# A change to a kernel

A Trainium2 kernel in Tile for eight cores. Each change is traced through the code before it is run; then its result is given, and at the end why.

## The inputs

From the reference program:

~~~python
kernel_name = 'mk_conv_attn_hybrid_d2_conv_nchw384_r2_262ab9'
~~~

The reference program's inputs, by name, type and shape, before any split over the cores:

~~~text
x: bfloat16 [32, 192, 32, 32]
L0_conv_w_qkv: bfloat16 [576, 192]
L0_conv_b_qkv: bfloat16 [576]
L0_conv_temperature: bfloat16 [8, 1, 1]
L0_conv_w_proj: bfloat16 [192, 192]
L0_conv_b_proj: bfloat16 [192]
L1_attn_Wq: bfloat16 [192, 192]
L1_attn_Wk: bfloat16 [192, 192]
L1_attn_Wv: bfloat16 [192, 192]
L1_ffn_W1: bfloat16 [768, 192]
L1_ffn_b1: bfloat16 [768]
L1_ffn_W2: bfloat16 [192, 768]
L1_ffn_b2: bfloat16 [192]
~~~

## The kernel

This version passes the check below. Lines that stand in the diff are not repeated here, as marked.

~~~python
import concourse.bass as bass
import concourse.tile as tile
from concourse import mybir
BF = mybir.dt.bfloat16
F32 = mybir.dt.float32
AF = mybir.ActivationFunctionType
OP = mybir.AluOpType
AX = mybir.AxisListType
ROUNDS = 4
N = 1024
SCALE = 192.0 ** -0.5
QB, QEPS = 128.0, 1e-5
def input_shard_spec():
    return {}
def kernel(tc, ins, outs):
    nc = tc.nc
    out = outs[0]
    from contextlib import ExitStack
    with ExitStack() as es:
        const = es.enter_context(tc.sbuf_pool(name="const", bufs=1))
        setup_cm = tc.sbuf_pool(name="setup", bufs=1)
        setup = setup_cm.__enter__()
        psg = es.enter_context(tc.psum_pool(name="psg", bufs=3))
        pss = es.enter_context(tc.psum_pool(name="pss", bufs=2))
        pso = es.enter_context(tc.psum_pool(name="pso", bufs=1))
        def ps_tile(shape, dt=F32):
            return psg.tile(shape, dt, name="ps", tag="ps")
        pid_sp = nc.sync.partition_id()
        pid_pl = nc.gpsimd.partition_id()
        x = ins["x"]
        xxb = [const.tile([97, 2, N], BF, name=f"xx{j}") for j in range(2)]
        xx = [xxb[j % 2] for j in range(ROUNDS)]
        def load_x(j):
            src = x[bass.ds(pid_sp + 8 * j, 1), :, :, :].rearrange("b (k p) h w -> p (b k) (h w)", p=96)
            nc.sync.dma_start(out=xx[j][0:96, :, :], in_=src)
        load_x(0)
        w_qkv = ins["L0_conv_w_qkv"]
        b_qkv = ins["L0_conv_b_qkv"]
        wnat = setup.tile([96, 4, 192], BF, name="wnat")
        nc.scalar.dma_start(out=wnat[:], in_=w_qkv[0:384, :].rearrange("(m p) c -> p m c", p=96))
        wqkT = const.tile([97, 2, 384], BF, name="wqkT")
        nc.scalar.dma_start(out=wqkT[96:97, 1, :], in_=b_qkv[0:384].unsqueeze(0))
        wv0 = const.tile([96, 2, 194], BF, name="wv0")
        nc.scalar.dma_start(out=wv0[:, :, 0:192], in_=w_qkv[384:576, :].rearrange("(m p) c -> p m c", p=96))
        nc.scalar.dma_start(out=wv0[:, :, 192:193], in_=b_qkv[384:576].rearrange("(m p) -> p m", p=96).unsqueeze(2))
        wpn = setup.tile([96, 2, 192], BF, name="wpn")
        nc.scalar.dma_start(out=wpn[:], in_=ins["L0_conv_w_proj"][:, :].rearrange("(m p) c -> p m c", p=96))
        temp = ins["L0_conv_temperature"]
        tempb = const.tile([96, 2], BF, name="tempb")
        for hd in range(8):
            nc.gpsimd.dma_start(
                out=tempb[24 * (hd % 4):24 * (hd % 4) + 24, hd // 4:hd // 4 + 1],
                in_=temp[hd, :, :].to_broadcast([24, 1]),
            )
# ... lines 55 to 73 stand in the diff
        identf = const.tile([128, 128], F32, name="identf")
        nc.gpsimd.affine_select(out=identf[:], in_=onesf[:], pattern=[[1, 128]], compare_op=OP.is_equal,
                                fill=0.0, base=0, channel_multiplier=-1)
        nc.vector.tensor_copy(out=ident[:], in_=identf[:])
        for j in range(2):
            nc.vector.memset(xx[j][96:97, 1, :], 1.0)
        xTb = [const.tile([128, 8, 194], BF, name=f"xTb{i}") for i in range(2)]
        Vb = [const.tile([128, 8, 6, 33], BF, name=f"Vb{i}") for i in range(2)]
# ... lines 82 to 87 stand in the diff
        nc.vector.memset(ones_row[:], 1.0)
        mhalf = const.tile([128, 8], F32, name="mhalf")
        nc.vector.memset(mhalf[:], -0.5)
        nc.gpsimd.memset(addI[:], 0.0)
        nc.gpsimd.affine_select(out=addI[0:96, 0, 0:96], in_=onesf[0:96, 0:96], pattern=[[1, 96]],
                                compare_op=OP.is_equal, fill=0.0, base=0, channel_multiplier=-1)
        nc.gpsimd.affine_select(out=addI[0:96, 1, 96:192], in_=onesf[0:96, 0:96], pattern=[[1, 96]],
                                compare_op=OP.is_equal, fill=0.0, base=0, channel_multiplier=-1)
        nc.vector.tensor_copy(out=addI[96:97, 1, :], in_=addrow[96:97, :])
        bmask = const.tile([96, 4, 24], F32, name="bmask")
        nc.gpsimd.memset(bmask[:], 0.0)
        nc.gpsimd.affine_select(out=bmask[:], in_=bmask[:], pattern=[[-24, 4], [0, 24]], compare_op=OP.is_ge,
                                fill=-30000.0, base=0, channel_multiplier=1)
        nc.gpsimd.affine_select(out=bmask[:], in_=bmask[:], pattern=[[24, 4], [0, 24]], compare_op=OP.is_ge,
                                fill=-30000.0, base=23, channel_multiplier=-1)
        for k in range(2):
            pw = ps_tile([96, 384], BF)
            for m in range(4):
                nc.tensor.transpose(pw[:, 96 * m:96 * m + 96], wnat[:, m, 96 * k:96 * k + 96], ident[0:96, 0:96])
            nc.vector.tensor_copy(out=wqkT[0:96, k, :], in_=pw[:])
        wpT = const.tile([96, 2, 192], BF, name="wpT")
        pw = ps_tile([96, 2, 192], BF)
        for k in range(2):
            for m in range(2):
                nc.tensor.transpose(pw[:, k, 96 * m:96 * m + 96], wpn[:, m, 96 * k:96 * k + 96], ident[0:96, 0:96])
        nc.vector.tensor_copy(out=wpT[:], in_=pw[:])
        grp = const.tile([128, 32], F32, name="grp")
        for g in range(6):
            nc.gpsimd.memset(grp[:, 6 * g:min(6 * g + 6, 32)], float(g))
        mygrp = const.tile([128, ROUNDS], F32, name="mygrp")
        vmask = const.tile([128, ROUNDS, 32], F32, name="vmask")
        valid = const.tile([128, ROUNDS], F32, name="valid")
        for j in range(ROUNDS):
            nc.gpsimd.tensor_copy(out=mygrp[:, j:j + 1], in_=grp[:, bass.ds(pid_pl + 8 * j, 1)])
            nc.vector.tensor_scalar(out=vmask[:, j, :], in0=grp[:], scalar1=mygrp[:, j:j + 1], scalar2=None,
                                    op0=OP.is_equal)
        nc.vector.tensor_scalar(out=valid[:], in0=mygrp[:], scalar1=5.0, scalar2=None, op0=OP.is_lt)
        def group_mean(wn, P, M, gs, nm):
            C = wn.shape[2]
            rows = setup.tile([P, M], F32, name=f"rows{nm}")
            nc.vector.tensor_reduce(out=rows[:], in_=wn[:], axis=AX.X, op=OP.add)
            ridx = setup.tile([P, M], F32, name=f"ridx{nm}")
            nc.gpsimd.iota(ridx[:], pattern=[[P, M]], base=0, channel_multiplier=1,
                           allow_small_or_imprecise_dtypes=True)
            ge = setup.tile([P, M, 6], F32, name=f"ge{nm}")
            for g in range(6):
                nc.vector.tensor_scalar(out=ge[:, :, g], in0=ridx[:], scalar1=float(gs * g) - 0.5, scalar2=None,
                                        op0=OP.is_gt)
            ind = setup.tile([P, M, 5], F32, name=f"ind{nm}")
            nc.vector.tensor_sub(out=ind[:], in0=ge[:, :, 0:5], in1=ge[:, :, 1:6])
            ok = setup.tile([P, M], F32, name=f"ok{nm}")
            nc.vector.tensor_scalar(out=ok[:], in0=ge[:, :, 5], scalar1=-1.0, scalar2=1.0, op0=OP.mult, op1=OP.add)
            iT = setup.tile([5, M * P], F32, name=f"iT{nm}")
            nc.gpsimd.iota(iT[:], pattern=[[1, M * P]], base=0, channel_multiplier=-gs,
                           allow_small_or_imprecise_dtypes=True)
            iT2 = setup.tile([5, M * P], F32, name=f"iT2{nm}")
            nc.vector.tensor_scalar(out=iT2[:], in0=iT[:], scalar1=-0.5, scalar2=None, op0=OP.is_gt)
            nc.vector.scalar_tensor_tensor(out=iT2[:], in0=iT[:], scalar=float(gs) - 0.5, in1=iT2[:],
                                           op0=OP.is_lt, op1=OP.mult)
            pg = ps_tile([5, 1])
            for m in range(M):
                nc.tensor.matmul(pg[:], lhsT=ind[:, m, :], rhs=rows[:, m:m + 1], start=(m == 0), stop=(m == M - 1))
            gm = setup.tile([5, 1], F32, name=f"gm{nm}")
            nc.vector.tensor_scalar(out=gm[:], in0=pg[:], scalar1=-1.0 / (gs * C), scalar2=None, op0=OP.mult)
            pm = ps_tile([P, M])
            for m in range(M):
                nc.tensor.matmul(pm[:, m:m + 1], lhsT=iT2[:, P * m:P * m + P], rhs=gm[:], start=True, stop=True)
            nmean = setup.tile([P, M], F32, name=f"nmean{nm}")
            nc.vector.tensor_copy(out=nmean[:], in_=pm[:])
            wb = setup.tile([P, M, C], BF, name=f"wb{nm}")
            for m in range(M):
# ... lines 159 to 165 stand in the diff
            for k in range(2):
# ... lines 167 to 173 stand in the diff
                for a in range(2):
                    nc.tensor.transpose(pw[:, 96 * a:96 * a + 96], wb2[:, a, 128 * m:128 * m + 128], ident[0:96, 0:96])
                nc.vector.tensor_copy(out=w2T[:, m, :], in_=pw[:])
        ffn_weights()
        setup_cm.__exit__(None, None, None)
# ... lines 179 to 198 stand in the diff
                p = ps_tile([128, 4, 256], BF)
                for q in range(4):
                    nt = 4 * hf + q
                    for k in range(2):
# ... lines 203 to 215 stand in the diff
                pT = ps_tile([97, 384])
                for k in range(2):
                    nc.tensor.matmul(pT[:], lhsT=gs[0:96 + k, k, 96 * a:96 * a + 97], rhs=wqkT[0:96 + k, k, :],
# ... lines 219 to 224 stand in the diff
                    nc.tensor.matmul(psq[:, blk:blk + 1], lhsT=pp[0:96 + k, k, 96 * blk:96 * blk + 96],
                                     rhs=ones_bf[0:96 + k, :], start=(k == 0), stop=(k == 1))
            sq = work.tile([96, 4], F32, name="sq")
            nc.vector.tensor_scalar(out=sq[:], in0=psq[:], scalar1=1e-24, scalar2=None, op0=OP.max)
            rn = work.tile([96, 4], F32, name="rn")
# ... lines 230 to 235 stand in the diff
                    nc.tensor.matmul(pS[:, b, :], lhsT=ts[0:96 + k, k, 192 + 96 * b:288 + 96 * b],
                                     rhs=wqkT[0:96 + k, k, 96 * b:96 * b + 96], start=(k == 0), stop=(k == 1))
            sT = work.tile([96, 2, 96], BF, name="sT")
# ... lines 239 to 244 stand in the diff
            z = work.tile([96, 2, 96], F32, name="z", bufs=1)
# ... lines 246 to 251 stand in the diff
            rsum = work.tile([96, 2], F32, name="rsum")
            for b in range(2):
                nc.scalar.activation(out=E[:, b, :], in_=z[:, b, :], func=AF.Exp, bias=nm[:, b:b + 1],
                                     accum_out=rsum[:, b:b + 1])
            rinv = work.tile([96, 2], F32, name="rinv")
            nc.vector.reciprocal(out=rinv[:], in_=rsum[:])
            A = work.tile([96, 2, 96], BF, name="A")
# ... lines 259 to 269 stand in the diff
                    nc.tensor.matmul(pM[:, a, :], lhsT=wv0[:, b, 96 * a:96 * a + 97], rhs=Bs[:, b, :],
# ... lines 271 to 278 stand in the diff
                    nt = 2 * pr + q
                    for k in range(2):
# ... lines 281 to 362 stand in the diff
        def absmax(src, P, n, dst):
            am = work.tile([128, 6 * 512], BF, name="amh", bufs=1)
            absval(am[0:P, 0:n].rearrange("p (a b) -> p a b", b=src.shape[-1]), src)
            while n > 512 and n % 2 == 0:
# ... lines 367 to 403 stand in the diff
            gm = work.tile([128, 32], F32, name=f"gmx{nm}")
            nc.vector.tensor_mul(out=gm[:, lo:hi], in0=pb[:, lo:hi], in1=vmask[:, j, lo:hi])
            g = work.tile([128, 1], F32, name=f"g{nm}")
            nc.vector.tensor_reduce(out=g[:], in_=gm[:, lo:hi], axis=AX.X, op=OP.max)
            d = work.tile([128, 2], F32, name=f"d{nm}")
            nc.vector.tensor_scalar(out=d[:, 0:1], in0=g[:], scalar1=QEPS, scalar2=1.0 / QB, op0=OP.add, op1=OP.mult)
            nc.vector.tensor_scalar(out=d[:, 1:2], in0=g[:], scalar1=1e-30, scalar2=1.0 / (QB - QEPS), op0=OP.max,
                                    op1=OP.mult)
            dm = work.tile([128, 1], F32, name=f"dm{nm}")
            nc.vector.tensor_max(out=dm[:], in0=d[:, 0:1], in1=d[:, 1:2])
            r = work.tile([128, 1], F32, name=f"r{nm}")
            nc.vector.reciprocal(out=r[:], in_=dm[:])
# ... lines 416 to 488 stand in the diff
~~~

## The check

Each version is built for the chip and then run in the instruction-level simulator with its race detector on. The run must end, and the outputs must be finite and agree with the reference within bounds. A version can fail by a data race, a semaphore race, a deadlock, NaN or inf, wrong values, a read of memory that it has not written, or a refusal by the build. The simulator fills memory that was never written with NaN and refuses most reads of bytes that still belong to an earlier tile. Tile gives a tile its slot at its first write; tiles of one tag take their slots in the order in which the code first writes them, while other ready work may be reordered; a deadlock over slots is found when the kernel is built.

## Change 1, to the kernel above

~~~diff
--- before.py
+++ after.py
@@ -55,19 +55,20 @@
         addI = const.tile([97, 2, 192], F32, name="addI")
         addrow = const.tile([97, 192], BF, name="addrow")
         nc.scalar.dma_start(out=addrow[96:97, :], in_=ins["L0_conv_b_proj"][:].unsqueeze(0))
-        load_x(1)
-        wl1 = {}
-        for nm in ("Wq", "Wk", "Wv"):
-            wl1[nm] = const.tile([96, 2, 192], BF, name=f"l1{nm}")
-            nc.sync.dma_start(out=wl1[nm][:], in_=ins["L1_attn_" + nm][:, :].rearrange("(k p) o -> p k o", p=96))
+        wq, wk, wvd = ins["L1_attn_Wq"], ins["L1_attn_Wk"], ins["L1_attn_Wv"]
+        wqk = const.tile([96, 2, 384], BF, name="wqk")
+        for lo, src in ((0, wq[:, 0:128]), (128, wk[:, 0:128]), (256, wq[:, 128:192]), (320, wk[:, 128:192])):
+            nc.sync.dma_start(out=wqk[:, :, lo:lo + src.shape[1]], in_=src.rearrange("(k p) o -> p k o", p=96))
+        wvl = const.tile([96, 2, 192], BF, name="wvl")
+        nc.sync.dma_start(out=wvl[:], in_=wvd[:, :].rearrange("(k p) o -> p k o", p=96))
         w1n = setup.tile([128, 6, 192], BF, name="w1n")
         nc.sync.dma_start(out=w1n[:], in_=ins["L1_ffn_W1"][:, :].rearrange("(m p) c -> p m c", p=128))
         w2n = setup.tile([96, 2, 768], BF, name="w2n")
         nc.sync.dma_start(out=w2n[:], in_=ins["L1_ffn_W2"][:, :].rearrange("(m p) c -> p m c", p=96))
-        b1b = const.tile([128, 6], BF, name="b1b")
-        nc.sync.dma_start(out=b1b[:], in_=ins["L1_ffn_b1"][:].rearrange("(m p) -> p m", p=128))
-        b2b = const.tile([96, 2], BF, name="b2b")
-        nc.sync.dma_start(out=b2b[:], in_=ins["L1_ffn_b2"][:].rearrange("(m p) -> p m", p=96))
+        w1T = const.tile([97, 2, 768], BF, name="w1T")
+        nc.sync.dma_start(out=w1T[96:97, 1, :], in_=ins["L1_ffn_b1"][:].unsqueeze(0))
+        b2r = const.tile([128, 1, 192], BF, name="b2r")
+        nc.sync.dma_start(out=b2r[:, 0, :], in_=ins["L1_ffn_b2"][:].unsqueeze(0).to_broadcast([128, 192]))
         onesf = const.tile([128, 128], F32, name="onesf")
         nc.vector.memset(onesf[:], 1.0)
         ident = const.tile([128, 128], BF, name="ident")
@@ -82,6 +83,9 @@
         for i in range(2):
             nc.vector.memset(xTb[i][:, :, 192:193], 1.0)
             nc.vector.memset(Vb[i][:, :, :, 32:33], 1.0)
+        xT2b = [const.tile([97, 2, N], BF, name=f"xT2b{i}") for i in range(2)]
+        for i in range(2):
+            nc.gpsimd.memset(xT2b[i][96:97, 1, :], 1.0)
         ones_bf = const.tile([128, 1], BF, name="ones_bf")
         nc.vector.memset(ones_bf[:], 1.0)
         ones_row = const.tile([1, 128], F32, name="ones_row")
@@ -159,7 +163,6 @@
                 nc.scalar.activation(out=wb[:, m, :], in_=wn[:, m, :], func=AF.Sign, bias=nmean[:, m:m + 1],
                                      scale=ok[:, m:m + 1])
             return wb
-        w1T = const.tile([96, 2, 768], BF, name="w1T")
         w2T = const.tile([128, 6, 192], BF, name="w2T")
         def ffn_weights():
             wb1 = group_mean(w1n, 128, 6, 153, "1")
@@ -167,7 +170,7 @@
                 pw = ps_tile([96, 768], BF)
                 for m in range(6):
                     nc.tensor.transpose(pw[:, 128 * m:128 * m + 128], wb1[:, m, 96 * k:96 * k + 96], ident[:])
-                nc.vector.tensor_copy(out=w1T[:, k, :], in_=pw[:])
+                nc.vector.tensor_copy(out=w1T[0:96, k, :], in_=pw[:])
             wb2 = group_mean(w2n, 96, 2, 38, "2")
             for m in range(6):
                 pw = ps_tile([128, 192], BF)
@@ -179,20 +182,22 @@
         work = es.enter_context(tc.sbuf_pool(name="work", bufs=2, reuse_waits="tile"))
         nbias = const.tile([128, 1], F32, name="nbias")
         nc.vector.memset(nbias[:], 0.0)
-        def layernorm(src, dst, n, stats_src, nm):
+        def layernorm(src, dst, lo, n, nm):
             st = work.tile([128, n, 6], F32, name=f"st{nm}")
+            mv = work.tile([128, n, 2], F32, name=f"mv{nm}")
             for i in range(n):
-                nc.vector.bn_stats(out=st[:, i, :], in_=stats_src(i))
-            mv = work.tile([128, n, 2], F32, name=f"mv{nm}")
+                nc.vector.bn_stats(out=st[:, i, :], in_=src[:, lo + i, :])
             for i in range(n):
                 nc.vector.bn_aggr(out=mv[:, i, :], in_=st[:, i, :])
             ve = work.tile([128, n], F32, name=f"ve{nm}")
             nc.vector.tensor_scalar(out=ve[:], in0=mv[:, :, 1], scalar1=1e-5, scalar2=None, op0=OP.add)
             rs = work.tile([128, n], F32, name=f"rs{nm}")
             nc.gpsimd.tensor_tensor(out=rs[:], in0=ve[:], in1=mhalf[:, 0:n], op=OP.pow)
+            nm_ = work.tile([128, n], F32, name=f"nm{nm}")
+            nc.vector.scalar_tensor_tensor(out=nm_[:], in0=mv[:, :, 0], scalar=-1.0, in1=rs[:], op0=OP.mult, op1=OP.mult)
             for i in range(n):
-                nc.vector.tensor_scalar(out=dst[:, i, :], in0=src[:, i, :], scalar1=mv[:, i, 0:1],
-                                        scalar2=rs[:, i:i + 1], op0=OP.subtract, op1=OP.mult)
+                nc.gpsimd.tensor_scalar(out=dst[:, lo + i, :], in0=src[:, lo + i, :], scalar1=rs[:, i:i + 1],
+                                        scalar2=nm_[:, i:i + 1], op0=OP.mult, op1=OP.add)
         def l0(j):
             xT = xTb[j % 2]
             for hf in range(2):
@@ -203,13 +208,16 @@
                         nc.tensor.transpose(p[:, q, 96 * k:96 * k + 96], xx[j][0:96, k, 128 * nt:128 * nt + 128],
                                             ident[0:96, 0:96])
                 nc.vector.tensor_copy(out=xT[:, 4 * hf:4 * hf + 4, 0:192], in_=p[:, :, 0:192])
+                yield
             pG = ps_tile([97, 2, 193])
             for a in range(2):
                 for nt in range(8):
                     nc.tensor.matmul(pG[:, a, :], lhsT=xT[:, nt, 96 * a:96 * a + 97], rhs=xT[:, nt, 0:193],
                                      start=(nt == 0), stop=(nt == 7))
+                yield
             gs = work.tile([97, 2, 194], BF, name="gs", bufs=1)
             nc.vector.tensor_copy(out=gs[:, :, 0:193], in_=pG[:])
+            yield
             ts = work.tile([97, 2, 384], BF, name="ts")
             pp = work.tile([97, 2, 384], BF, name="pp", bufs=1)
             for a in range(2):
@@ -219,6 +227,7 @@
                                      start=(k == 0), stop=(k == 1))
                 nc.vector.tensor_copy(out=ts[0:96 + a, a, :], in_=pT[0:96 + a, :])
                 nc.vector.tensor_mul(out=pp[0:96 + a, a, :], in0=pT[0:96 + a, :], in1=wqkT[0:96 + a, a, :])
+            yield
             psq = ps_tile([96, 4])
             for blk in range(4):
                 for k in range(2):
@@ -230,6 +239,7 @@
             nc.gpsimd.tensor_tensor(out=rn[:], in0=sq[:], in1=mhalf[0:96, 0:4], op=OP.pow)
             rqt = work.tile([96, 2], F32, name="rqt")
             nc.vector.tensor_mul(out=rqt[:], in0=rn[:, 0:2], in1=tempb[:])
+            yield
             pS = ps_tile([96, 2, 96])
             for b in range(2):
                 for k in range(2):
@@ -239,6 +249,7 @@
             for b in range(2):
                 nc.vector.tensor_scalar(out=sT[:, b, :], in0=pS[:, b, :], scalar1=rn[:, 2 + b:3 + b], scalar2=None,
                                         op0=OP.mult)
+            yield
             pS2 = ps_tile([96, 2, 96], BF)
             for b in range(2):
                 nc.tensor.transpose(pS2[:, b, :], sT[:, b, :], ident[0:96, 0:96])
@@ -246,6 +257,7 @@
             for b in range(2):
                 nc.vector.scalar_tensor_tensor(out=z[:, b, :], in0=pS2[:, b, :], scalar=rqt[:, b:b + 1],
                                                in1=bmask[:].rearrange("p a b -> p (a b)"), op0=OP.mult, op1=OP.add)
+            yield
             nm = work.tile([96, 2], F32, name="nmx")
             nc.vector.tensor_reduce(out=nm[:], in_=z[:], axis=AX.X, op=OP.max, negate=True)
             E = work.tile([96, 2, 96], F32, name="E", bufs=1)
@@ -259,11 +271,13 @@
             for b in range(2):
                 nc.vector.tensor_scalar(out=A[:, b, :], in0=E[:, b, :], scalar1=rinv[:, b:b + 1], scalar2=None,
                                         op0=OP.mult)
+            yield
             pB = ps_tile([96, 2, 192])
             for b in range(2):
                 nc.tensor.matmul(pB[:, b, :], lhsT=A[:, b, :], rhs=wpT[:, b, :], start=True, stop=True)
             Bs = work.tile([96, 2, 192], BF, name="Bs")
             nc.vector.tensor_copy(out=Bs[:], in_=pB[:])
+            yield
             pM = ps_tile([97, 2, 192])
             for a in range(2):
                 for b in range(2):
@@ -271,8 +285,10 @@
                                      start=(b == 0), stop=(b == 1))
             MT = work.tile([97, 2, 192], BF, name="MT")
             nc.vector.tensor_add(out=MT[:], in0=pM[:], in1=addI[:])
+            yield
             tb = work.tile([128, 8, 192], BF, name="tb")
             xn = work.tile([128, 8, 192], BF, name="xn", bufs=1)
+            S[j]["tb"], S[j]["xn"] = tb, xn
             for pr in range(4):
                 pt = ps_tile([128, 2, 192])
                 for q in range(2):
@@ -281,82 +297,110 @@
                         nc.tensor.matmul(pt[:, q, :], lhsT=xx[j][0:96 + k, k, 128 * nt:128 * nt + 128],
                                          rhs=MT[0:96 + k, k, :], start=(k == 0), stop=(k == 1))
                 nc.vector.tensor_copy(out=tb[:, 2 * pr:2 * pr + 2, :], in_=pt[:])
-            layernorm(tb, xn, 8, lambda i: tb[:, i, :], "a")
-            return tb, xn
-        def transpose_half(src, dst, hf, eng):
+                yield
+                if pr % 2 == 1:
+                    layernorm(tb, xn, 2 * pr - 2, 4, "a")
+                    yield
+        def transpose_half(src, dst, hf):
             p = ps_tile([96, 2, 512], BF)
             for q in range(4):
                 for k in range(2):
                     nc.tensor.transpose(p[:, k, 128 * q:128 * q + 128], src[:, 4 * hf + q, 96 * k:96 * k + 96], ident[:])
-            nc.vector.tensor_copy(out=dst[:, :, 512 * hf:512 * hf + 512], in_=p[:])
+            nc.vector.tensor_copy(out=dst[0:96, :, 512 * hf:512 * hf + 512], in_=p[:])
         UNITS = {0: [[0], [1, 3], [2]], 1: [[0], [1], [2], [3], [4], [5, 7], [6]]}
-        def attn(j, tb, xn):
+        def qkv(j):
             xnT = work.tile([96, 2, N], BF, name="xnT", bufs=1)
-            qT = work.tile([96, 2, N], BF, name="qT")
-            kT = work.tile([96, 2, N], BF, name="kT")
+            qa = work.tile([128, N], BF, name="qa")
+            ka = work.tile([128, N], BF, name="ka")
+            qb = work.tile([64, N], BF, name="qb")
+            kb = work.tile([64, N], BF, name="kb")
+            S[j]["qk"] = (qa, ka, qb, kb)
             V = Vb[j % 2]
             for hf in range(2):
-                transpose_half(xn, xnT, hf, None)
-                for dst, w in ((qT, wl1["Wq"]), (kT, wl1["Wk"])):
-                    for a in range(2):
-                        p = ps_tile([96, 512])
-                        for k in range(2):
-                            nc.tensor.matmul(p[:], lhsT=w[:, k, 96 * a:96 * a + 96],
-                                             rhs=xnT[:, k, 512 * hf:512 * hf + 512], start=(k == 0), stop=(k == 1))
-                        nc.vector.tensor_copy(out=dst[:, a, 512 * hf:512 * hf + 512], in_=p[:])
+                transpose_half(S[j]["xn"], xnT, hf)
+                yield
+                c = slice(512 * hf, 512 * hf + 512)
+                for blk in range(3):
+                    p = ps_tile([128, 512])
+                    for k in range(2):
+                        nc.tensor.matmul(p[:], lhsT=wqk[:, k, 128 * blk:128 * blk + 128], rhs=xnT[:, k, c],
+                                         start=(k == 0), stop=(k == 1))
+                    if blk < 2:
+                        nc.vector.tensor_copy(out=(qa, ka)[blk][:, c], in_=p[:])
+                    else:
+                        nc.vector.tensor_copy(out=qb[:, c], in_=p[0:64, :])
+                        nc.vector.tensor_copy(out=kb[:, c], in_=p[64:128, :])
+                    yield
                 for pr in range(2):
                     p = ps_tile([128, 2, 192])
+                    nt = 4 * hf + 2 * pr
                     for q in range(2):
-                        nt = 4 * hf + 2 * pr + q
                         for k in range(2):
-                            nc.tensor.matmul(p[:, q, :], lhsT=xnT[:, k, 128 * nt:128 * nt + 128],
-                                             rhs=wl1["Wv"][:, k, :], start=(k == 0), stop=(k == 1))
-                    nt = 4 * hf + 2 * pr
+                            nc.tensor.matmul(p[:, q, :], lhsT=xnT[:, k, 128 * (nt + q):128 * (nt + q) + 128],
+                                             rhs=wvl[:, k, :], start=(k == 0), stop=(k == 1))
                     nc.vector.tensor_copy(out=V[:, nt:nt + 2, :, 0:32],
                                           in_=p[:].rearrange("p a (h d) -> p a h d", h=6))
-            t2 = work.tile([128, 8, 192], BF, name="t2")
-            for b in range(2):
-                for pr in range(3):
-                    heads = (2 * pr, 2 * pr + 1)
-                    where = {}
-                    for unit in UNITS[b]:
-                        s = pss.tile([128, 2, 512], F32, name="s")
-                        pt = work.tile([128, 2, 512], BF, name="pt", bufs=12)
-                        off = 0
-                        for kt in unit:
-                            q0 = max(512 * b, 128 * kt)
-                            n = 512 * b + 512 - q0
-                            for hi, h in enumerate(heads):
-                                r, a = 32 * (h % 3), h // 3
-                                nc.tensor.matmul(s[:, hi, off:off + n], lhsT=kT[r:r + 32, a, 128 * kt:128 * kt + 128],
-                                                 rhs=qT[r:r + 32, a, q0:q0 + n], start=True, stop=True)
-                            where[kt] = (pt, off, q0)
-                            off += n
-                        nc.scalar.activation(out=pt[:, :, 0:off], in_=s[:, :, 0:off], func=AF.Exp, bias=nbias[:],
-                                             scale=SCALE)
-                        for kt in unit:
-                            if kt >= 4 * b:
-                                _, o, q0 = where[kt]
-                                nc.gpsimd.affine_select(out=pt[:, :, o:o + 128], in_=pt[:, :, o:o + 128],
-                                                        pattern=[[0, 2], [1, 128]], compare_op=OP.is_ge, fill=0.0,
-                                                        base=0, channel_multiplier=-1)
-                    po = pso.tile([128, 4, 2, 33], F32, name="po")
-                    for i in range(4):
-                        qt = 4 * b + i
-                        for hi, h in enumerate(heads):
-                            for kt in range(qt + 1):
-                                ptile, o, q0 = where[kt]
-                                c = o + 128 * qt - q0
-                                nc.tensor.matmul(po[:, i, hi, :], lhsT=ptile[:, hi, c:c + 128], rhs=V[:, kt, h, :],
-                                                 start=(kt == 0), stop=(kt == qt))
-                    ri = work.tile([128, 4, 2, 1], F32, name="ri")
-                    nc.vector.reciprocal(out=ri[:], in_=po[:, :, :, 32:33])
-                    nc.vector.tensor_tensor(
-                        out=t2[:, 4 * b:4 * b + 4, 64 * pr:64 * pr + 64].rearrange("p i (h d) -> p i h d", h=2),
-                        in0=po[:, :, :, 0:32], in1=ri[:].to_broadcast([128, 4, 2, 32]), op=OP.mult)
-                nc.vector.tensor_add(out=t2[:, 4 * b:4 * b + 4, :], in0=tb[:, 4 * b:4 * b + 4, :],
-                                     in1=t2[:, 4 * b:4 * b + 4, :])
-            return t2
+                    yield
+        def attn(j, b):
+            qa, ka, qb, kb = S[j]["qk"]
+            V, tb = Vb[j % 2], S[j]["tb"]
+            if b == 0:
+                S[j]["t2"] = work.tile([128, 8, 192], BF, name="t2", bufs=4)
+            t2 = S[j]["t2"]
+            def pv(pr, where):
+                heads = (2 * pr, 2 * pr + 1)
+                po = pso.tile([128, 4, 2, 33], F32, name="po")
+                for i in range(4):
+                    qt = 4 * b + i
+                    for hi, h in enumerate(heads):
+                        for kt in range(qt + 1):
+                            ptile, o, q0 = where[kt]
+                            c = o + 128 * qt - q0
+                            nc.tensor.matmul(po[:, i, hi, :], lhsT=ptile[:, hi, c:c + 128], rhs=V[:, kt, h, :],
+                                             start=(kt == 0), stop=(kt == qt))
+                    yield
+                ri = work.tile([128, 4, 2, 1], F32, name="ri")
+                nc.vector.reciprocal(out=ri[:], in_=po[:, :, :, 32:33])
+                nc.vector.tensor_tensor(
+                    out=t2[:, 4 * b:4 * b + 4, 64 * pr:64 * pr + 64].rearrange("p i (h d) -> p i h d", h=2),
+                    in0=po[:, :, :, 0:32], in1=ri[:].to_broadcast([128, 4, 2, 32]), op=OP.mult)
+                yield
+            late = iter(())
+            for pr in range(3):
+                where = {}
+                for unit in UNITS[b]:
+                    s = pss.tile([128, 2, 512], F32, name="s")
+                    pt = work.tile([128, 2, 512], BF, name="pt", bufs=14)
+                    off = 0
+                    for kt in unit:
+                        q0 = max(512 * b, 128 * kt)
+                        n = 512 * b + 512 - q0
+                        for hi in range(2):
+                            h = 2 * pr + hi
+                            r, qs, ks = (32 * h, qa, ka) if h < 4 else (32 * h - 128, qb, kb)
+                            nc.tensor.matmul(s[:, hi, off:off + n], lhsT=ks[r:r + 32, 128 * kt:128 * kt + 128],
+                                             rhs=qs[r:r + 32, q0:q0 + n], start=True, stop=True,
+                                             tile_position=(r, 0))
+                        where[kt] = (pt, off, q0)
+                        off += n
+                    nc.scalar.activation(out=pt[:, :, 0:off], in_=s[:, :, 0:off], func=AF.Exp, bias=nbias[:],
+                                         scale=SCALE)
+                    for kt in unit:
+                        if kt >= 4 * b:
+                            _, o, q0 = where[kt]
+                            nc.gpsimd.affine_select(out=pt[:, :, o:o + 128], in_=pt[:, :, o:o + 128],
+                                                    pattern=[[0, 2], [1, 128]], compare_op=OP.is_ge, fill=0.0,
+                                                    base=0, channel_multiplier=-1)
+                    next(late, None)
+                    yield
+                for _ in late:
+                    pass
+                late = pv(pr, where)
+            for _ in late:
+                pass
+            nc.vector.tensor_add(out=t2[:, 4 * b:4 * b + 4, :], in0=tb[:, 4 * b:4 * b + 4, :],
+                                 in1=t2[:, 4 * b:4 * b + 4, :])
+            yield
         def absval(dst, src):
             nc.vector.tensor_scalar(out=dst.bitcast(mybir.dt.uint16), in0=src.bitcast(mybir.dt.uint16),
                                     scalar1=0x7FFF, scalar2=None, op0=OP.bitwise_and)
@@ -367,37 +411,41 @@
                 n //= 2
                 nc.vector.tensor_max(out=am[0:P, 0:n], in0=am[0:P, 0:n], in1=am[0:P, n:2 * n])
             nc.vector.tensor_reduce(out=dst, in_=am[0:P, 0:n], axis=AX.X, op=OP.max)
-        def core_max(am, P, K, nm):
-            pa = ps_tile([K, P])
+        def core_max(am, P, nm):
+            pa = ps_tile([1, P])
             nc.tensor.transpose(pa[:], am[:], identf[0:P, 0:P])
-            m1 = work.tile([K, 1], F32, name=f"m1{nm}")
+            m1 = work.tile([1, 1], F32, name=f"m1{nm}", bufs=ROUNDS)
             nc.vector.tensor_reduce(out=m1[:], in_=pa[:], axis=AX.X, op=OP.max)
             return m1
-        def ffn1(j, t2):
+        def ffn1(j, hf):
+            t2 = S[j]["t2"]
+            if hf == 0:
+                S[j]["y1"] = work.tile([128, 6, N], BF, name="y1", bufs=3)
+                S[j]["am"] = work.tile([128, 12], F32, name="am1")
+            y1, am = S[j]["y1"], S[j]["am"]
             xn2 = work.tile([128, 8, 192], BF, name="xn2", bufs=1)
-            xnT2 = work.tile([96, 2, N], BF, name="xnT2", bufs=1)
-            t2T = work.tile([96, 2, N], BF, name="t2T", bufs=3)
-            y1 = work.tile([128, 6, N], BF, name="y1", bufs=2)
-            layernorm(t2, xn2, 8, lambda i: t2[:, i, :], "b")
-            am2 = work.tile([128, 2], F32, name="am2")
-            for hf in range(2):
-                transpose_half(xn2, xnT2, hf, None)
-                for m in range(6):
-                    p = ps_tile([128, 512])
-                    for k in range(2):
-                        nc.tensor.matmul(p[:], lhsT=w1T[:, k, 128 * m:128 * m + 128],
-                                         rhs=xnT2[:, k, 512 * hf:512 * hf + 512], start=(k == 0), stop=(k == 1))
-                    nc.vector.tensor_scalar(out=y1[:, m, 512 * hf:512 * hf + 512], in0=p[:],
-                                            scalar1=b1b[:, m:m + 1], scalar2=None, op0=OP.add)
-                transpose_half(t2, t2T, hf, None)
-                absmax(y1[:, :, 512 * hf:512 * hf + 512], 128, 6 * 512, am2[:, hf:hf + 1])
-            am1 = work.tile([128, 1], F32, name="am1")
-            nc.vector.tensor_max(out=am1[:], in0=am2[:, 0:1], in1=am2[:, 1:2])
-            sc = core_max(am1, 128, 1, "1")
-            return y1, t2T, sc
+            xnT2 = xT2b[j % 2]
+            layernorm(t2, xn2, 4 * hf, 4, "b")
+            yield
+            transpose_half(xn2, xnT2, hf)
+            yield
+            for m in range(6):
+                p = ps_tile([128, 512])
+                for k in range(2):
+                    nc.tensor.matmul(p[:], lhsT=w1T[0:96 + k, k, 128 * m:128 * m + 128],
+                                     rhs=xnT2[0:96 + k, k, 512 * hf:512 * hf + 512], start=(k == 0), stop=(k == 1))
+                nc.scalar.copy(out=y1[:, m, 512 * hf:512 * hf + 512], in_=p[:])
+                nc.vector.tensor_reduce(out=am[:, 6 * hf + m:6 * hf + m + 1], in_=p[:], axis=AX.X, op=OP.max,
+                                        apply_absolute_value=True)
+                yield
+            if hf == 1:
+                am1 = work.tile([128, 1], F32, name="amr")
+                nc.vector.tensor_reduce(out=am1[:], in_=am[:], axis=AX.X, op=OP.max)
+                exchange(v1, j, core_max(am1, 128, "1"))
+                yield
         v1 = const.tile([1, 32], F32, name="v1")
         v2 = const.tile([1, 32], F32, name="v2")
-        recv = [const.tile([96, 8, 2 * N], BF, name=f"recv{j}") for j in range(1)]
+        recv = [nc.dram_tensor(f"recv{j}", [96, 8, 2 * N], BF) for j in range(ROUNDS)]
         def scale_of(v, j, lo, hi, nm):
             pb = ps_tile([128, 32])
             nc.tensor.matmul(pb[:, lo:hi], lhsT=ones_row[:], rhs=v[:, lo:hi], start=True, stop=True)
@@ -416,73 +464,106 @@
             s = work.tile([128, 1], F32, name=f"s{nm}")
             nc.vector.tensor_mul(out=s[:], in0=r[:], in1=valid[:, j:j + 1])
             return s
-        def ffn2(j, y1, lo, hi):
-            s = scale_of(v1, j, lo, hi, "q")
-            h = y1
-            y2 = work.tile([96, 2, N], BF, name="y2", bufs=2)
+        RNG = {0: (0, 16), 1: (8, 24), 2: (8, 24), 3: (24, 32)}
+        def ffn2(j):
+            y1 = S[j]["y1"]
+            s = scale_of(v1, j, *RNG[j], "q")
+            y2 = S[j]["y2"] = work.tile([128, 8, 192], BF, name="y2", bufs=3)
+            yield
             for hf in range(2):
-                nc.scalar.activation(out=h[:, :, 512 * hf:512 * hf + 512], in_=y1[:, :, 512 * hf:512 * hf + 512],
-                                     func=AF.Gelu, scale=s[:])
-                for a in range(2):
-                    p = ps_tile([96, 512])
+                c = slice(512 * hf, 512 * hf + 512)
+                nc.scalar.activation(out=y1[:, :, c], in_=y1[:, :, c], func=AF.Gelu, scale=s[:])
+            yield
+            for pr in range(4):
+                p = ps_tile([128, 2, 192])
+                for q in range(2):
+                    nt = 2 * pr + q
                     for m in range(6):
-                        nc.tensor.matmul(p[:], lhsT=w2T[:, m, 96 * a:96 * a + 96], rhs=h[:, m, 512 * hf:512 * hf + 512],
+                        nc.tensor.matmul(p[:, q, :], lhsT=y1[:, m, 128 * nt:128 * nt + 128], rhs=w2T[:, m, :],
                                          start=(m == 0), stop=(m == 5))
-                    nc.vector.tensor_scalar(out=y2[:, a, 512 * hf:512 * hf + 512], in0=p[:],
-                                            scalar1=b2b[:, a:a + 1], scalar2=None, op0=OP.add)
-            am3 = work.tile([96, 1], F32, name="am3")
-            absmax(y2[:], 96, 2 * N, am3[:])
-            sc = core_max(am3, 96, 1, "2")
-            return y2, sc
-        def ffn3(j, y2, t2T, lo, hi):
-            s = scale_of(v2, j, lo, hi, "z")
+                    yield
+                nc.vector.tensor_tensor(out=y2[:, 2 * pr:2 * pr + 2, :], in0=p[:],
+                                        in1=b2r[:].to_broadcast([128, 2, 192]), op=OP.add)
+            am3 = work.tile([128, 1], F32, name="am3")
+            absmax(y2[:], 128, 8 * 192, am3[:])
+            exchange(v2, j, core_max(am3, 128, "2"))
+            yield
+        def ffn3(j):
+            y2, t2 = S[j]["y2"], S[j]["t2"]
+            s = scale_of(v2, j, *RNG[j], "z")
+            ot = work.tile([128, 8, 192], BF, name="ot", bufs=1)
             o = work.tile([96, 2, N], BF, name="o", bufs=1)
-            nc.vector.scalar_tensor_tensor(out=o[:], in0=y2[:], scalar=s[0:96, :], in1=t2T[:], op0=OP.mult, op1=OP.add)
-            return o
-        GROUPS = [list(range(8))]
+            yield
+            for hf in range(2):
+                c = slice(4 * hf, 4 * hf + 4)
+                nc.vector.scalar_tensor_tensor(out=ot[:, c, :], in0=y2[:, c, :], scalar=s[:], in1=t2[:, c, :],
+                                               op0=OP.mult, op1=OP.add)
+                transpose_half(ot, o, hf)
+                yield
+            gather(j, o)
+            yield
         def exchange(v, j, sc):
-            with tc.collective(replica_groups=GROUPS, shared_outs=[v[:]], sems=1) as cc:
-                dst = v[:, 8 * j:8 * j + 8]
-                inc = cc.remote_dma_broadcast_einops(dst, sc[:], remote_sem=cc.sems[0], repeat="R p c -> S p (R c)")
-                cc.wait_inc(cc.sems[0], inc, acquire=[dst])
+            dst = v[:, 8 * j:8 * j + 8]
+            sem = next(sems)
+            inc = cc.remote_dma_broadcast_einops(dst, sc[:], remote_sem=sem, repeat="R p c -> S p (R c)")
+            cc.wait_inc(sem, inc, acquire=[dst])
         def gather(j, o):
-            rv = recv[0]
-            with tc.collective(replica_groups=GROUPS, shared_outs=[rv[:]], sems=1) as cc:
-                inc = cc.remote_dma_broadcast_einops(rv[:], o[:].rearrange("p a n -> p (a n)"), remote_sem=cc.sems[0],
-                                                     repeat="R p c -> S p R c")
-                cc.wait_inc(cc.sems[0], inc, acquire=[rv[:]])
+            rv = recv[j]
+            sem = next(sems)
+            inc = cc.remote_dma_broadcast_einops(rv[:, :, :], o[:].rearrange("p a n -> p (a n)"), remote_sem=sem,
+                                                 repeat="R p c -> S p R c")
+            cc.wait_inc(sem, inc, acquire=[rv[:, :, :]])
             for k in range(2):
                 nc.sync.dma_start(
                     out=out[8 * j:8 * j + 8, 96 * k:96 * k + 96, :, :].rearrange("r p h w -> p r (h w)"),
-                    in_=rv[:].rearrange("p r (k n) -> p r k n", k=2)[:, :, k, :])
-        st = [None] * ROUNDS
-        RNG1 = {0: (0, 16), 1: (8, 24), 2: (8, 24), 3: (24, 32)}
-        pend2 = {}
-        def second(js):
-            for j in js:
-                y1, t2T = st[j]
-                y2, sc = ffn2(j, y1, *RNG1[j])
-                pend2[j] = (y2, t2T)
-                exchange(v2, j, sc)
-        def third(js):
-            for j in js:
-                y2, t2T = pend2[j]
-                o = ffn3(j, y2, t2T, *RNG1[j])
-                gather(j, o)
-        for j in range(ROUNDS):
-            tb, xn = l0(j)
-            if j + 2 < ROUNDS:
-                load_x(j + 2)
-            t2 = attn(j, tb, xn)
-            y1, t2T, sc = ffn1(j, t2)
-            st[j] = (y1, t2T)
-            exchange(v1, j, sc)
-            if j == 1:
-                second([0])
-            if j == 2:
-                second([1])
-                third([0])
-                second([2])
-                third([1, 2])
-        second([3])
-        third([3])
+                    in_=rv[:, :, :].rearrange("p r (k n) -> p r k n", k=2)[:, :, k, :])
+        S = [dict() for _ in range(ROUNDS)]
+        from itertools import chain
+        def weave(main, streams):
+            debt = [0.0] * len(streams)
+            for _ in main:
+                for i, (g, r) in enumerate(streams):
+                    debt[i] += r
+                    while debt[i] >= 1:
+                        debt[i] -= 1
+                        next(g, None)
+            for g, _ in streams:
+                for _ in g:
+                    pass
+        def run(g):
+            for _ in g:
+                pass
+        with tc.collective(replica_groups=[list(range(8))], sems=3 * ROUNDS,
+                           shared_outs=[v1[:], v2[:]] + [r[:, :, :] for r in recv]) as cc:
+            sems = iter(cc.sems)
+            run(l0(0))
+            run(qkv(0))
+            def prep(j):
+                if j + 1 < ROUNDS:
+                    load_x(j + 1)
+                    yield from l0(j)
+                    yield from qkv(j)
+                elif j < ROUNDS:
+                    yield from l0(j)
+                    yield from qkv(j)
+            for j in range(ROUNDS):
+                nxt = prep(j + 1)
+                if j == 0:
+                    first, second = iter(()), ffn1(0, 0)
+                elif j == 1:
+                    first, second = ffn1(0, 1), ffn1(1, 0)
+                elif j == 2:
+                    first, second = ffn1(1, 1), chain(ffn2(0), ffn1(2, 0))
+                else:
+                    first, second = ffn1(2, 1), chain(ffn2(1), ffn2(2), ffn1(3, 0), ffn3(0), ffn3(1), ffn3(2))
+                head = [(first, 1.2)] if j else []
+                def part(n):
+                    for _ in range(n):
+                        if next(nxt, 0) == 0:
+                            return
+                        yield
+                weave(attn(j, 0), head + [(part(11), 1.0)])
+                weave(attn(j, 1), [(nxt, 1.2), (second, 0.5 if j < 2 else 1.2 if j == 2 else 2.2)])
+            run(ffn1(3, 1))
+            run(ffn2(3))
+            run(ffn3(3))
~~~

### Trace

1. The hunks in order.
   - Loads: `load_x(1)` goes. `wl1` becomes `wqk` [96,2,384] and `wvl`. `b1b`/`b2b` become row 96 of `w1T` [97,2,768] and the broadcast `b2r`.
   - `xT2b` is added, two [97,2,1024] tiles with row 96 set to 1.0. The `w1T` copy now writes rows 0:96.
   - `layernorm` takes `lo, n` and applies on GpSimd.
   - `l0` becomes a generator and stores `tb`, `xn` in `S[j]`.
   - `qkv(j)` is split off, with `qa, ka` [128,N] and `qb, kb` [64,N].
   - `attn(j, b)` delays PV through `late`; `pt` has 14 bufs, `t2` 4.
   - `ffn1`, `ffn2`, `ffn3` are generators; `y1` has 3 bufs; `y2` is token-major.
   - `recv` becomes four DRAM tensors, under one collective with 12 semaphores.
   - The driver becomes `weave` with `prep`.

2. Packed Q/K. The source widths 128, 128, 64, 64 fill columns 0:128, 128:256, 256:320, 320:384, so all 384 are written. For `blk == 2`, `p[0:64]` goes to `qb` and `p[64:128]` to `kb`. In `attn`, h=0..3 gives r=0,32,64,96 in `qa, ka`; h=4,5 gives r=0,32 in `qb, kb`. Each row start agrees with `tile_position=(r, 0)`. Can different row tiles write one bank? `s` is [128,2,512] fp32, 2 KiB per `hi`, so the two heads of a pair use different banks; a reused slot first waits for the Exp that read it.

3. Folded biases. With k=1, the matmul reads `w1T[0:97, 1]` and `xnT2[0:97, 1]`. Row 96 comes from the `L1_ffn_b1` DMA and from the `xT2b[i][96:97, 1, :]` memset. With k=0 it reads only 0:96. `transpose_half` writes `dst[0:96]`, so the ones survive in both halves. These new rows all have writers.

4. `pt` lifetimes. For b=1 there are seven units per `pr`. While pr=1 writes seven tiles, pr=0's seven are still wanted by `pv`, which makes 14, equal to `bufs=14`. `late` is drained before the next `pv` is created, so pr=2 reuses the slots of pr=0 after their reads. `po` has one buffer, and only one `pv` runs at a time. No slot cycle appears here.

5. `ps` tiles, three slots. `ffn2` holds `p` across yields while `nxt` may write `pT`, `pT`, `psq`. Can the fourth tile block the first one's release? The remaining matmuls into that first tile read `y1` and `w2T`, neither produced by the waiting stream, so they can run as ready work. PSUM totals 3 + 2·2 + 1 = 8 banks.

6. Longer lifetimes. `y1(0)`, `y1(1)`, `y1(2)` coexist in three slots; `y1(3)` is first written after `ffn2(1)` in the chain. `y2(0..2)` fill three slots, and `y2(3)` comes after `ffn3(0)`. `t2` has four. `tb(j+2)` is first written only after `attn(j, 1)`, which ends the reads of `tb(j)`, so two suffice.

7. Exchange order. `ffn2(0)` reads `v1[0:16]`; rounds 0 and 1 are exchanged by `ffn1(0,1)` in j=1 and `ffn1(1,1)` in the first weave of j=2, which drains before `ffn2(0)` starts. `ffn2(1)` reads 8:24; round 2 is exchanged by `ffn1(2,1)` in the first weave of j=3. For `v2`, `ffn3(0)` follows `ffn2(1)`, and `ffn3(1)` follows `ffn2(2)`. Semaphores: 4 + 4 + 4 calls of `next(sems)` use exactly `3 * ROUNDS` = 12, each once. No counter is shared by two broadcasts.

8. The removed `load_x(1)`. Which statement now loads round 1? The passing code called `load_x(0)`, `load_x(1)`, then `load_x(j + 2)` for j=0,1, giving 2 and 3. The new calls are `load_x(0)` at the top and, in `prep(j)`, `load_x(j + 1)` followed by `yield from l0(j)`. By hand:
   - `run(l0(0))` and `run(qkv(0))` use round 0, loaded.
   - j=0: `prep(1)` runs `load_x(2)`, then `l0(1)`.
   - j=1: `prep(2)` runs `load_x(3)`, then `l0(2)`.
   - j=2: `prep(3)` takes the `elif` and loads nothing.
   - j=3: `prep(4)` does nothing.

   The calls are 0, 2, 3. Round 1 is never loaded.

9. What `l0(1)` then reads. `xx[1]` is `xxb[1]`; `load_x(2)` writes `xxb[0]`, the other buffer. The only earlier write to `xxb[1]` is `nc.vector.memset(xx[j][96:97, 1, :], 1.0)`, one row of one half. `load_x(3)` does target `xxb[1]`, but it is written in `prep(2)`, after all reads of `l0(1)`, so it must wait behind them. The first transposes of `l0(1)` take `xx[j][0:96, k, 128 * nt:128 * nt + 128]`: rows 0 to 95, never written. The memset has already given the tile its slot, so the missing bytes are not a slot matter. No ordering of ready work can fill them in time.

10. Consequence downstream. The NaN fill would pass through the transposes. That is the effect; the read in step 9 is the cause and comes first.

11. Remaining operands. GpSimd's `tensor_scalar` in `layernorm` has only SBUF operands (`rs`, `nm_`, `src`, `dst`), as needed since the Trainium skill says GpSimd cannot access PSUM. In `ffn1`, the `nc.scalar.copy` and the VectorE reduce both read `p`. The skill's PSUM page makes same-bank reads by two engines a collision, but Tile orders the accesses of one tile by bank. `b2r[:].to_broadcast([128, 2, 192])` expands the size-1 middle dim. The four `recv` tensors left SBUF, more than paying for the `y1` growth.

12. Weighing. The slot, semaphore and operand questions found no fault. The round-1 omission is certain on every schedule: `l0(1)` reads `xxb[1][0:96]` with no prior writer. The forecast is a read of never-written memory, with NaN as the follow-on symptom if the read itself is not what gets reported.

Verdict before the run: it reads memory that it has not written, or goes out of bounds (chance of passing: 3 in 100).

### Result

The version produced NaN or inf.

~~~text
concourse.bass_interp.WorkerFailure: Worker process crashed during simulation: 1 (exit code 1), 2 (exit code 1), 3 (exit code 1), 4 (exit code 1), 5 (exit code 1), 6 (exit code 1), 7 (exit code 1), 8 (exit code 1)
Worker 1 raised bass_rust.NonfiniteError: ps_610 has 98304 nan elements, 100%
(The other workers' errors are in this exception's `raised`, and on stderr.)
~~~

## Trying a fix

Step 9 of the trace found this: `l0(1)` transposes the unwritten rows 0:96 of `xx[1]`. `ps_610` has 98304 NaN elements, 100%, which fits the `[:, :, 0:192]` part of one transpose tile, 128 * 4 * 192. The removed `load_x(1)` set it off.

~~~diff
--- before.py
+++ after.py
@@ -56,4 +56,5 @@
         addrow = const.tile([97, 192], BF, name="addrow")
         nc.scalar.dma_start(out=addrow[96:97, :], in_=ins["L0_conv_b_proj"][:].unsqueeze(0))
+        load_x(1)
         wq, wk, wvd = ins["L1_attn_Wq"], ins["L1_attn_Wk"], ins["L1_attn_Wv"]
         wqk = const.tile([96, 2, 384], BF, name="wqk")
~~~

The loads become 0, 1, 2, 3. Round 1 fills `xxb[1]` before `l0(1)`, and `load_x(3)` reuses it after those reads. Rows 0:96 do not overlap the ones row, and no tile or semaphore is added, so space is unchanged. The build already succeeded. What remains is anything the early NaN hid: reuse of the single `o` under one open collective, the DRAM `recv` tensors, or the numerical bounds. None shows a fault in the printed lines, so a pass is likely. Chance of passing: 82 in 100.

The patched version passed the check.

The run confirms the cause: with `load_x(1)` back, the check passes; the patched version was not run on a chip. The patch cures the fault and gives up nothing of the change, since `prep` keeps its loads one round ahead. The cause's "which fits" does not identify the tile: 98304 is also 96 * 2 * 512, the tile of `transpose_half`. The printed loads leave out no other round.

## Why change 1 failed

The rule comes from the check's text: memory that was never written holds NaN, so each round needs a load before its first read. Before the change, `load_x(0)` and `load_x(1)` in setup filled both buffers, and `load_x(j + 2)` kept the distance at two rounds.

On a chip this does harm: the code never fetches samples 8 to 15 of `x`, so `out[8:16]` would be computed from whatever `xxb[1]` held (not run).

The trace in hindsight. Steps 8 and 9 decided it. The message shows NaN, the consequence in step 10, not a refused read, which step 12 allowed for.

Step 11 is false: "The four `recv` tensors left SBUF". Only one stood there (`for j in range(1)`), 8·2048·2 = 32768 bytes per partition; the third `y1` buffer adds 12288.

Step 6 is false: "`y1(0)`, `y1(1)`, `y1(2)` coexist". In the chain `ffn2(0)` precedes `ffn1(2, 0)`, so in code order the last read of `y1(0)` comes before `y1(2)` is first written.

Step 4 overcounts with "which makes 14". `next(late, None)` runs after each unit and `pv` writes its matmuls in four steps, so in code order the last read of pr=0's tiles comes after the fourth unit of pr=1: in that order at most 7 + 4 = 11 are wanted at once.

Step 5 is false in its example, "`pT`, `pT`, `psq`". `part(11)` takes `prep(3)` through its first 11 yields, past `pT` and `psq`, in the first weave of j=2, so beside `ffn2(0)` it writes only `pM` and later tiles; in j=3 `nxt` is empty.

The patched version settles the doubts on semaphores and operands for the simulator only.

To carry over. When a prefetch distance changes, list every load call by round from the setup to the last trip, and check that each round is loaded before its first read.
